# A fifth gather slot in the edge loop's row ring, with the two-deep buffers re-indexed by block number

A Trainium2 kernel in raw Bass, reviewed for correctness before it was run.

## The reference

~~~python
import numpy as np
import jax
import jax.numpy as jnp
def _softmax(x, axis=-1):
    return jax.nn.softmax(x, axis=axis)
def _gelu(x):
    return jax.nn.gelu(x, approximate=True)
def _silu(x):
    return jax.nn.silu(x)
def _sigmoid(x):
    return jax.nn.sigmoid(x)
def _layernorm(x, axis=-1, eps=1e-05):
    m = jnp.mean(x, axis=axis, keepdims=True)
    v = jnp.var(x, axis=axis, keepdims=True)
    return (x - m) / jnp.sqrt(v + eps)
def _scatter_add(tgt, idx, src, axis=0):
    return tgt.at[idx].add(src)
def _segment_sum(src, seg, n):
    return jax.ops.segment_sum(src, seg, n)
kernel_name = 'mk_gps_d1_gnn_r8_977a46'
def setup_inputs(seed: int=0):
    np.random.seed(seed)
    _w = jnp.asarray
    def _rec_inputs():
        import jax
        import jax.numpy as jnp
        _gk = jax.random.key(seed)
        x = -0.0003713 + 1 * jax.random.normal(jax.random.fold_in(_gk, 1), (6250, 256), jnp.float32)
        _s = jax.random.randint(jax.random.fold_in(_gk, 2), (100000,), 0, 6250, jnp.int32)
        _d = jax.random.randint(jax.random.fold_in(_gk, 3), (100000,), 0, 6250, jnp.int32)
        _loop = jnp.arange(6250, dtype=jnp.int32)
        src = jnp.concatenate([_s, _d, _loop])
        dst = jnp.concatenate([_d, _s, _loop])
        _o = jnp.argsort(dst, stable=True)
        src = src[_o]
        dst = dst[_o]
        return (x, src, dst)
    x, src, dst = _rec_inputs()
    def _L0_gnn_setup():
        import jax, jax.numpy as jnp
        import numpy as np
        N_NODES = 6250
        N_EDGES = 100000
        IN_DIM = 256
        HEADS = 4
        F_HEAD = 64
        NEG_SLOPE = 0.2
        key = jax.random.key(seed)
        k1, k2, k3, k4, k5 = jax.random.split(key, 5)
        x = jax.random.normal(k1, (N_NODES, IN_DIM), dtype=jnp.float32)
        edge_index = jax.random.randint(k2, (2, N_EDGES), 0, N_NODES, dtype=jnp.int64)
        scale = 1.0 / np.sqrt(IN_DIM)
        W = jax.random.normal(k3, (HEADS, IN_DIM, F_HEAD), dtype=jnp.float32) * scale
        att_src = jax.random.normal(k4, (HEADS, F_HEAD), dtype=jnp.float32) * scale
        att_dst = jax.random.normal(k5, (HEADS, F_HEAD), dtype=jnp.float32) * scale
        bias = jnp.zeros((HEADS * F_HEAD,), dtype=jnp.float32)
        return {'x': x, 'edge_index': edge_index, 'W': W, 'att_src': att_src, 'att_dst': att_dst, 'bias': bias}
    _L0_gnn_all = _L0_gnn_setup()
    _L0_gnn_in = {k: v for k, v in _L0_gnn_all.items() if k in ('W', 'att_src', 'att_dst', 'bias')}
    del _L0_gnn_all
    def _L0_mix_setup():
        import jax, jax.numpy as jnp
        import numpy as np
        DIM = 256
        HEADS = 4
        DIM_HEAD = 32
        NUM_MEM = 4
        HIDDEN = HEADS * DIM_HEAD
        SCALE = DIM_HEAD ** (-0.5)
        def rmsnorm(x, g):
            n = jnp.linalg.norm(x, axis=-1, keepdims=True)
            return x / jnp.maximum(n, 1e-12) * g * x.shape[-1] ** 0.5
        key = jax.random.key(seed)
        ks = jax.random.split(key, 8)
        B, N = (4, 2048)
        return {'x': jax.random.normal(ks[0], (B, N, DIM), jnp.float32), 't': jax.random.normal(ks[1], (B,), jnp.float32), 'w_qkv': jax.random.normal(ks[2], (DIM, 3 * HIDDEN), jnp.float32) * 0.02, 'mem_kv': jax.random.normal(ks[3], (2, HEADS, DIM_HEAD, NUM_MEM), jnp.float32), 'w_out': jax.random.normal(ks[4], (HIDDEN, DIM), jnp.float32) * 0.02, 'b_out': jnp.zeros((DIM,), jnp.float32), 'g_out': jnp.ones((DIM,), jnp.float32), 'g_pre': jnp.ones((DIM,), jnp.float32)}
    _L0_mix_all = _L0_mix_setup()
    _L0_mix_in = {k: v for k, v in _L0_mix_all.items() if k in ('t', 'w_qkv', 'mem_kv', 'w_out', 'b_out', 'g_out', 'g_pre')}
    del _L0_mix_all
    def _L0_ffn_setup():
        import jax, jax.numpy as jnp
        import numpy as np
        E = 8
        K = 2
        D = 256
        H = 512
        DOUT = 256
        EPS = 1e-05
        key = jax.random.key(seed)
        ks = jax.random.split(key, 9)
        s = 0.02
        return {'x': jax.random.normal(ks[0], (4, 1024, D), jnp.float32), 'gamma': 1.0 + 0.05 * jax.random.normal(ks[1], (D,), jnp.float32), 'beta': 0.05 * jax.random.normal(ks[2], (D,), jnp.float32), 'Wr': 0.01 * jax.random.normal(ks[3], (D, E), jnp.float32), 'br': jnp.zeros((E,), jnp.float32), 'W1': s * jax.random.normal(ks[4], (E, D, H), jnp.float32), 'b1': s * jax.random.normal(ks[5], (E, H), jnp.float32), 'W2': s * jax.random.normal(ks[6], (E, H, DOUT), jnp.float32), 'b2': s * jax.random.normal(ks[7], (E, DOUT), jnp.float32)}
    _L0_ffn_all = _L0_ffn_setup()
    _L0_ffn_in = {k: v for k, v in _L0_ffn_all.items() if k in ('gamma', 'beta', 'Wr', 'br', 'W1', 'b1', 'W2', 'b2')}
    del _L0_ffn_all
    return {'x': x, 'src': src, 'dst': dst, 'L0_gnn_W': _L0_gnn_in['W'], 'L0_gnn_att_src': _L0_gnn_in['att_src'], 'L0_gnn_att_dst': _L0_gnn_in['att_dst'], 'L0_gnn_bias': _L0_gnn_in['bias'], 'L0_mix_t': _L0_mix_in['t'], 'L0_mix_w_qkv': _L0_mix_in['w_qkv'], 'L0_mix_mem_kv': _L0_mix_in['mem_kv'], 'L0_mix_w_out': _L0_mix_in['w_out'], 'L0_mix_b_out': _L0_mix_in['b_out'], 'L0_mix_g_out': _L0_mix_in['g_out'], 'L0_mix_g_pre': _L0_mix_in['g_pre'], 'L0_ffn_gamma': _L0_ffn_in['gamma'], 'L0_ffn_beta': _L0_ffn_in['beta'], 'L0_ffn_Wr': _L0_ffn_in['Wr'], 'L0_ffn_br': _L0_ffn_in['br'], 'L0_ffn_W1': _L0_ffn_in['W1'], 'L0_ffn_b1': _L0_ffn_in['b1'], 'L0_ffn_W2': _L0_ffn_in['W2'], 'L0_ffn_b2': _L0_ffn_in['b2']}
def reference(x, src, dst, L0_gnn_W, L0_gnn_att_src, L0_gnn_att_dst, L0_gnn_bias, L0_mix_t, L0_mix_w_qkv, L0_mix_mem_kv, L0_mix_w_out, L0_mix_b_out, L0_mix_g_out, L0_mix_g_pre, L0_ffn_gamma, L0_ffn_beta, L0_ffn_Wr, L0_ffn_br, L0_ffn_W1, L0_ffn_b1, L0_ffn_W2, L0_ffn_b2):
    import jax
    import jax.numpy as jnp
    def _L0_gnn_ref(x, edge_index, W, att_src, att_dst, bias):
        import jax, jax.numpy as jnp
        import numpy as np
        N_NODES = 6250
        N_EDGES = 100000
        IN_DIM = 256
        HEADS = 4
        F_HEAD = 64
        NEG_SLOPE = 0.2
        N = x.shape[0]
        H, Fh = att_src.shape
        loops = jnp.arange(N, dtype=edge_index.dtype)
        src = jnp.concatenate([edge_index[0], loops])
        dst = jnp.concatenate([edge_index[1], loops])
        h = jnp.einsum('nd,hdf->nhf', x, W)
        a_src = jnp.einsum('nhf,hf->nh', h, att_src)
        a_dst = jnp.einsum('nhf,hf->nh', h, att_dst)
        e = jax.nn.leaky_relu(a_src[src] + a_dst[dst], NEG_SLOPE)
        emax = jax.lax.stop_gradient(jax.ops.segment_max(e, dst, num_segments=N))
        ex = jnp.exp(e - emax[dst])
        denom = jax.ops.segment_sum(ex, dst, num_segments=N)
        alpha = ex / denom[dst]
        msg = h[src] * alpha[:, :, None]
        out = jax.ops.segment_sum(msg, dst, num_segments=N)
        return out.reshape(N, H * Fh) + bias
    def _L0_mix_ref(x, t, w_qkv, mem_kv, w_out, b_out, g_out, g_pre):
        import jax, jax.numpy as jnp
        import numpy as np
        DIM = 256
        HEADS = 4
        DIM_HEAD = 32
        NUM_MEM = 4
        HIDDEN = HEADS * DIM_HEAD
        SCALE = DIM_HEAD ** (-0.5)
        def rmsnorm(x, g):
            n = jnp.linalg.norm(x, axis=-1, keepdims=True)
            return x / jnp.maximum(n, 1e-12) * g * x.shape[-1] ** 0.5
        b, n, c = x.shape
        xn = rmsnorm(x, g_pre)
        qkv = xn @ w_qkv
        q, k, v = jnp.split(qkv, 3, axis=-1)
        def to_heads(z):
            return z.reshape(b, n, HEADS, DIM_HEAD).transpose(0, 2, 3, 1)
        q, k, v = map(to_heads, (q, k, v))
        mk = jnp.broadcast_to(mem_kv[0], (b, HEADS, DIM_HEAD, NUM_MEM))
        mv = jnp.broadcast_to(mem_kv[1], (b, HEADS, DIM_HEAD, NUM_MEM))
        k = jnp.concatenate([mk, k], axis=-1)
        v = jnp.concatenate([mv, v], axis=-1)
        q = jax.nn.softmax(q, axis=-2) * SCALE
        k = jax.nn.softmax(k, axis=-1)
        context = jnp.einsum('bhdn,bhen->bhde', k, v)
        out = jnp.einsum('bhde,bhdn->bhen', context, q)
        out = out.transpose(0, 3, 1, 2).reshape(b, n, HIDDEN)
        out = rmsnorm(out @ w_out + b_out, g_out)
        return out + x
    def _L0_ffn_ref(x, gamma, beta, Wr, br, W1, b1, W2, b2):
        import jax, jax.numpy as jnp
        import numpy as np
        E = 8
        K = 2
        D = 256
        H = 512
        DOUT = 256
        EPS = 1e-05
        mu = jnp.mean(x, axis=-1, keepdims=True)
        var = jnp.mean(jnp.square(x - mu), axis=-1, keepdims=True)
        xn = (x - mu) * jax.lax.rsqrt(var + EPS) * gamma + beta
        logits = jnp.einsum('bsd,de->bse', xn, Wr) + br
        top_vals, top_idx = jax.lax.top_k(logits, K)
        w = jax.nn.softmax(top_vals, axis=-1)
        w_full = jnp.einsum('bsk,bske->bse', w, jax.nn.one_hot(top_idx, E, dtype=w.dtype))
        y = jnp.zeros(x.shape[:-1] + (DOUT,), x.dtype)
        for e in range(E):
            h = jax.nn.gelu(jnp.einsum('bsd,dh->bsh', xn, W1[e]) + b1[e], approximate=False)
            y_e = jnp.einsum('bsh,hd->bsd', h, W2[e]) + b2[e]
            y = y + y_e * w_full[..., e, None]
        return y
    edge_index = jnp.stack([src, dst])
    xn = _layernorm(x, axis=-1)
    x = x + _L0_gnn_ref(xn, edge_index, L0_gnn_W, L0_gnn_att_src, L0_gnn_att_dst, L0_gnn_bias) + _L0_mix_ref(xn[None], L0_mix_t, L0_mix_w_qkv, L0_mix_mem_kv, L0_mix_w_out, L0_mix_b_out, L0_mix_g_out, L0_mix_g_pre)[0]
    x = x + _L0_ffn_ref(_layernorm(x, axis=-1)[None], L0_ffn_gamma, L0_ffn_beta, L0_ffn_Wr, L0_ffn_br, L0_ffn_W1, L0_ffn_b1, L0_ffn_W2, L0_ffn_b2)[0]
    return x
_drawn_inputs = setup_inputs
def setup_inputs(seed=0):
    import zlib
    import numpy as np
    out = dict(_drawn_inputs(seed))
    spreads = {'L0_gnn_bias': (0.0, 0.1),
     'L0_mix_b_out': (0.0, 0.1),
     'L0_mix_g_out': (1.0, 0.2),
     'L0_mix_g_pre': (1.0, 0.6),
     'L0_ffn_br': (0.0, 0.372)}
    factors = {'L0_gnn_att_dst': 4.807,
     'L0_mix_w_qkv': 8.0,
     'L0_mix_mem_kv': 8.0,
     'L0_mix_w_out': 8.0,
     'L0_ffn_gamma': 8.0,
     'L0_ffn_beta': 8.0,
     'L0_ffn_Wr': 3.463,
     'L0_ffn_b1': 22.9,
     'L0_ffn_b2': 8.0}
    for name, (base, spread) in spreads.items():
        noise = np.random.default_rng([zlib.crc32(name.encode()), seed]).standard_normal(out[name].shape)
        drawn = base * np.exp(spread * noise) if base else spread * noise
        out[name] = jnp.asarray(drawn.astype(out[name].dtype))
    for name, factor in factors.items():
        out[name] = (out[name] * factor).astype(out[name].dtype)
    return out
~~~

## The kernel before

This version passed the check below.

Parts that the change does not touch are left out, as marked.

~~~python
from contextlib import ExitStack
import concourse.bass as bass
from concourse import mybir
ALU = mybir.AluOpType
ACT = mybir.ActivationFunctionType
AX = mybir.AxisListType
F32 = mybir.dt.float32
I32 = mybir.dt.int32
P = 128
N_NODES = 6250
DIM = 256
TILES = -(-N_NODES // P)
N_PAD = TILES * P
LAST = N_NODES - (TILES - 1) * P
KC = DIM // P
G_HEADS = 4
F_HEAD = DIM // G_HEADS
HC = F_HEAD + 1
ROW = G_HEADS * HC + 2 * G_HEADS
SLOPE = 0.2
LN_EPS = 1e-5
N_EDGES = 206250
SUB = 4
BLOCK = SUB * P
BLOCKS = -(-N_EDGES // BLOCK)
WIN = 32
ACC_C = N_PAD // WIN + 1
REGION = 15600
WINDOWS = -(-N_NODES // WIN)
GUARD = 40.0
M_HEADS = 4
D_HEAD = 32
HID = M_HEADS * D_HEAD
N_MEM = 4
KV_W = 2 * HID + 4
EXPERTS = 8
FF = 512
FC = FF // P
MT = 2 * P
MOE_TILES = (2 * N_NODES + EXPERTS * (MT - 1)) // MT
GT = 7
CAP = N_PAD + MT
SIZES = [7, 7, 7, 7, 7, 7, 4, 3]
assert sum(SIZES) == TILES and max(SIZES) == GT
EARLY = len(SIZES) - 1
ROWS_U = 36
MROW = DIM + 4
TURNED = 5
TURN_U = 33
THIRDS = ((0, 3), (3, 5), (5, 7))
SUM_STEPS = tuple((1 + i) / 16 for i in range(8))
TILE_STEPS = tuple(1 + i / 8 for i in range(GT))
ROW_STEPS = (0,) + SUM_STEPS + TILE_STEPS + (4, 5, 5.3, 5.6) + tuple(range(6, TURN_U + 18))
SLOT = 5 * P
# ... lines 55 to 66 left out
def bcast(ap, axis, n):
# ... lines 68 to 70 left out
    return v.to_broadcast(shape)
def at(n, size=1):
    return bass.ds(n * size, size)
def gps_layer(nc, x, xT, src, dst, firsts, g_W, g_asrc, g_adst, g_bias, w_qkv, mem_kv, w_out, b_out, g_out, g_pre,
              gamma, beta, Wr, br, W1, b1, W2, b2, out):
    table = nc.dram_tensor("node_table", [N_PAD, ROW], F32)
    base_rows = nc.dram_tensor("base_rows", [N_PAD, DIM], F32)
    qkv_rows = nc.dram_tensor("qkv_rows", [N_PAD, KV_W + HID], F32)
    expert_in = nc.dram_tensor("expert_in", [EXPERTS * (CAP + MT), MROW], F32)
    y_rows = nc.dram_tensor("y_rows", [CARRIED * MT + P, DIM], F32)
    run_rows = nc.dram_tensor("run_rows", [GT * SLOT, MROW], F32)
    ctx = ExitStack()
    with ctx:
        def sb(name, shape, dt=F32, stack=ctx):
            return stack.enter_context(nc.sbuf_tensor(name, shape, dt))
# ... lines 86 to 109 left out
        ticks = ctx.enter_context(nc.semaphore("ticks"))
        added = ctx.enter_context(nc.semaphore("carry_added"))
        dve_steps = Own(None, ctx.enter_context(nc.semaphore("dve_steps")))
# ... lines 113 to 121 left out
        weights_in = ctx.enter_context(nc.semaphore("weights_in"))
# ... lines 123 to 139 left out
ROW_SEMS = ("row_in", "x1_ready", "x1_out", "var_ready", "dev_ready", "scale_ready", "n_ready", "n_ps", "nT_ready", "l_ps",
            "l_read", "picked", "counted", "exp_in", "exp_out", "routed", "sent", "ring_free")
TURN_SEMS = ("chosen", "turned", "turned_out", "run_in", "run_out", "h_in")
def row_semaphores(nc, ctx, tag):
    return {n: ctx.enter_context(nc.semaphore(f"{tag}_{n}")) for n in ROW_SEMS}
# ... lines 145 to 150 left out
EARLY_TILES = sum(SIZES[:EARLY])
MAIN_TURNED = sum(SIZES[:TURNED])
MAIN_SENT = sum(SIZES[TURNED:EARLY - 1])
HALF_RUNS = 8 * EXPERTS
EARLY_PAIRS = pairs_in(SIZES[:EARLY])
# ... lines 156 to 159 left out
ROWS_SIZE = 10460
def rows_part(g, sems, ps):
# ... lines 162 to 167 left out
    AW = G_HEADS * HC
    E = EXPERTS
# ... lines 170 to 201 left out
    def sums(eng, r, some=range(G_HEADS), runs_of=range(SUB)):
        for h in some:
            runs = acc3[h * WIN:(h + 1) * WIN, r.first * SUB:(r.first + r.gt) * SUB, :].rearrange("p (t c) f -> p t c f", c=SUB)
            for c in runs_of:
                eng.dma_start(a_all[c * WIN:(c + 1) * WIN, 0:r.gt, h * HC:(h + 1) * HC], runs[:, :, c, :]).then_inc(row_in, 16)
    part.sums = sums
    def sync(sp, r, u):
# ... lines 209 to 283 left out
    def scalar(act, r, u):
# ... lines 285 to 306 left out
        elif u == 10:
            act.wait_ge(var_ready, 2 * r.k + 2)
            act.activation(sdev_all[:, 0:n], mv_all[:, 0:n, 1], ACT.Sqrt, bias=eps2[:, 0:1], scale=1.0 + LN_EPS).then_inc(dev_ready, 1)
        for j in range(n)[2 * (u - 12):2 * (u - 11)] if u >= 12 else ():
            if j == 0:
                act.wait_ge(scale_ready, r.k + 1)
                act.wait_ge(ring_free, r.k + 1)
            act.activation(sent_rows[:, j, 0:DIM], x_all[:, j, :], ACT.Identity,
                           bias=shift_all[:, j:j + 1], scale=scale_all[:, j:j + 1]).then_inc(n_ready, 1)
        for j in pair(u, 14, r):
            act.wait_ge(n_ps, pair_end(j, r))
# ... lines 318 to 321 left out
        if u == 31:
            act.wait_ge(exp_in, r.k + 1)
            act.activation(t1_all[:, 0:n], t1_all[:, 0:n], ACT.Exp).then_inc(exp_out, 1)
        j = turn_half(r, u, 2)
        if j is not None:
# ... lines 327 to 329 left out
            if m >= 4 and c == 0:
                run_in[m % 4].wait(act, 16 * (m // 4))
            act.activation(sorted_rows[m % 4][:, c, :], ps[3][:, 0:MROW], ACT.Copy).then_inc(turned_out.sem, 1)
    part.scalar = scalar
    def tensor(pe, r, u):
        GE = r.gt * E
# ... lines 336 to 478 left out
CARRY = 7
LISTS = [CARRY, CARRY, CARRY, CARRY, 7, 4]
CARRIED = 4 * CARRY
KNOWN = sum(LISTS) - CARRIED
REST = MOE_TILES - CARRIED
LAST_LIST = REST - KNOWN
GATHERED_TILES = 5 * GT
ZERO_ROW = CARRIED * MT
LISTED = CARRIED // CARRY
PLACE_STEPS = EXPERTS * (LISTED + 1)
# ... lines 489 to 495 left out
def tile_list(dve, own, g, count, tiles, partial, parts=(0, 1)):
# ... lines 497 to 499 left out
    E = EXPERTS
# ... lines 501 to 517 left out
def rooms_left(dve, own, g, partial):
    taken, cap, done, unit, room, room_i, upto, coef = (g[k] for k in (
        "taken", "cap", "done", "unit", "room", "room_i", "upto", "coef"))
    E = EXPERTS
# ... lines 522 to 689 left out
    carried.vector = vector
    return carried
def main_stage(nc, g):
    acc, region, ident, ones, valid, spans, w_self, drep, bm, mask_te, spot, run_rows = (g[k] for k in (
        "acc", "region", "ident", "ones", "valid", "spans", "w_self", "drep", "bm", "mask_te", "spot", "run_rows"))
    table, base_rows, qkv_rows, expert_in = (g[k] for k in ("table", "base_rows", "qkv_rows", "expert_in"))
    before, token_i, token, rank_i, rank, cap_i, cap, taken, mask_et, wr, brow, affine, eps2 = (g[k] for k in (
        "before", "token_i", "token", "rank_i", "rank", "cap_i", "cap", "taken", "mask_et", "wr", "brow", "affine", "eps2"))
    b1T, ramp_i, ramp, unit, done, carry_e, carry_s = (g[k] for k in (
        "b1T", "ramp_i", "ramp", "unit", "done", "carry_e", "carry_s"))
    src_idx, dst_raw = g["src_idx"], g["dst_raw"]
    acc3 = acc[:, 0:ACC_C * HC].rearrange("p (c f) -> p c f", f=HC)
    LATE = ACC_C * HC
    x_all = acc[:, LATE:LATE + TILES * DIM].rearrange("p (t d) -> p t d", d=DIM)
    TAIL = 120 * HC
    SL, ML = 4, 4
    XG = 7
    X_GROUPS = TILES // XG
    XR = 4
    XT, XN = 3, 3
    SUMS_W = 2 * HC
    A0 = 4
    K0 = A0 + TILES + 4
    B0 = K0 + 4
    C0 = B0 + 18
    C_STEP = 8
    BASE_AT = 8 + XG
    FREE_FROM = C0 + C_STEP * (X_GROUPS - 1) + BASE_AT + XG + 2
    FREE_FROM += (-FREE_FROM) % SUB
    CARRY_AT, CARRY_STEP = BLOCKS - 146, 5
    STARTS = [FREE_FROM + d for d in (0, 36, 72, 108, 144, 197)]
    AT = {0: 0, 4: 9, 5: 10, 5.3: 11, 5.6: 12, 6: 13, 7: 14, 8: 15, 9: 16, 10: 16, 11: 17}
# ... lines 722 to 725 left out
    TURN_AT = AT[TURN_U]
    STEPS, RUN_STEPS = {}, {}
# ... lines 728 to 733 left out
    QUICK = STARTS[-1] + 33
# ... lines 735 to 740 left out
    SENDS = {}
# ... lines 742 to 803 left out
    EARLY_END, LAST_END = 2 * GT * SUB * HC, LATE + TILES * DIM
# ... lines 805 to 811 left out
    PLACES_END = last_at[0]
# ... lines 813 to 839 left out
    TURNED_X = XN * KC * XG * P
# ... lines 841 to 856 left out
    HALF = (BLOCKS + 1) // 2
    dif, bad, badc = (after_x(1, HALF * SUB)[:, 0, :] for _ in range(3))
    first_of, early_of = after_x(1, BLOCKS)[:, 0, :], after_x(1, BLOCKS)[:, 0, :]
    with ExitStack() as ctx:
        def sem(name):
            return ctx.enter_context(nc.semaphore(name))
        def sb(name, shape, dt=F32):
            return ctx.enter_context(nc.sbuf_tensor(name, shape, dt))
        def pb(name):
            return ctx.enter_context(nc.psum_tensor(name, [P, 512], F32))
# ... lines 867 to 886 left out
        XT_BEFORE = [len(range(i, X_GROUPS, XN)) if i < XN else 0 for i in range(XT)]
# ... lines 888 to 913 left out
        N_LOADS = KC + 3
# ... lines 915 to 930 left out
        MIX_LOADS, ROW_LOADS = 8, 5 + FC
        g["edge_buffers"].update(mix_loads=mix_loads, MIX_LOADS=MIX_LOADS, x_in=x_in, smax_T=smax_T, gdiag=gdiag, gmax_ps=gmax_ps, smax_ready=smax_ready)
        NOTES_AT, FIRST_AT = STARTS[4] + 50, STARTS[5] + 45
        noted_ps, blank_ready, blank_out = Since(smax_T, 1), Since(gmax_ps, 1), Since(x_in[0], 16)
        C_LAST = C0 + C_STEP * (X_GROUPS - 1)
        def ex_ps(s):
            return ps_p[s % 2][:, SUMS_W:SUMS_W + SUB * G_HEADS].rearrange("p (j h) -> p j h", h=G_HEADS)
        def carry_at(n, v):
# ... lines 939 to 1058 left out
        def _(pool):
            pool.memset(ident[:, :], 0.0).then_inc(own_p, 1)
            pool.memset(ones[:, :], 1.0).then_inc(consts, 1)
            pool.memset(valid[:, :], 1.0).then_inc(own_p, 1)
# ... lines 1063 to 1069 left out
            pool.affine_select(out=bm, in_=bm, compare_op=ALU.is_ge, fill=0.0, base=0,
                               pattern=[[-WIN, SUB], [0, 8]], channel_multiplier=1).then_inc(own_p, 1)
            pool.wait_ge(own_p, 4)
            pool.affine_select(out=bm, in_=bm, compare_op=ALU.is_ge, fill=0.0, base=WIN - 1,
                               pattern=[[WIN, SUB], [0, 8]], channel_multiplier=-1).then_inc(consts, 1)
            pool.memset(src_idx[:, BLOCKS * SUB:], 0).then_inc(consts, 1)
            pool.iota(win_i, [[1, WIN]], base=0, channel_multiplier=0).then_inc(consts, 1)
            pool.iota(part_i, [[0, 1]], base=0, channel_multiplier=1).then_inc(consts, 1)
            pool.memset(qkv[:, :, KV_W + HID - 4:], 1.0).then_inc(consts, 1)
# ... lines 1079 to 1087 left out
            pool.affine_select(out=before[:, :], in_=before[:, :], compare_op=ALU.is_gt, fill=0.0, base=0,
                               pattern=[[1, P]], channel_multiplier=-1).then_inc(consts, 1)
            pool.dma_start(w_q[:, :, :], g["w_qkv"].rearrange("(c p) n -> p c n", p=P)).then_inc(mix_loads, 16)
            pool.dma_start(gpre[:, :], g["g_pre"]).then_inc(mix_loads, 16)
            pool.dma_start(bias_row[:, :], g["g_bias"].partition_broadcast(P)).then_inc(mix_loads, 16)
            for i, a in enumerate((g["b_out"], g["g_out"])):
                pool.dma_start(mix_rows[:, i, :], a.partition_broadcast(P)).then_inc(mix_loads, 16)
            pool.dma_start(w_o[:, :], g["w_out"]).then_inc(mix_loads, 16)
            pool.dma_start(mem_k[:, :], g["mem_kv"][0]).then_inc(mix_loads, 16)
            pool.dma_start(mem_v[:, 0:HID], g["mem_kv"][1]).then_inc(mix_loads, 16)
            for i in (X_GROUPS - 3, X_GROUPS - 2):
                pool.wait_ge(h_ps, XG * (i + 1))
                pool.memzero(xT_group[:, i % XN].rearrange("p c n -> p (c n)")).then_inc(zeroed, 1)
            pool.wait_ge(mix_loads, 16 * MIX_LOADS)
            pool.wait_ge(sd_ready, X_GROUPS)
            for i in range(2):
                pool.wait_ge(table_out[i], 16 * XG * ((X_GROUPS + 1 - i) // 2))
            def body(n, s):
                if not isinstance(n, int) or n >= SL:
                    pool.wait_ge(block_ps, n - (SL - 1))
                for j in range(SUB):
                    pool.indirect_dma_start(
                        out=rows[:, s, j, :], out_offset=None, in_=table[:, :],
                        in_offset=bass.IndirectOffsetOnAxis(ap=src_idx[:, n * SUB + j:n * SUB + j + 1], axis=0),
                    ).then_inc(gathered[s], 16)
            pool.wait_ge(src_in, 16)
            for n in range(SL):
# ... lines 1115 to 1121 left out
            for s in range(SL):
                pool.wait_ge(gathered[s], 64 * len(range(s, BLOCKS, SL)))
        @block.scalar
        def _(act):
# ... lines 1126 to 1128 left out
            def deviation(i):
                r = slice(i * XG, (i + 1) * XG)
                act.wait_ge(stats, i + 1)
                act.activation(s1[:, r], mv[:, r, 1], ACT.Sqrt, bias=eps[:, 0:1])
                act.activation(s2[:, r], mv[:, r, 1], ACT.Sqrt, scale=float(DIM)).then_inc(sqrts, 1)
            def table_rows(n):
                i, j = n // XG, n % XG
# ... lines 1136 to 1139 left out
                act.activation(hrow[:, i % 2, j, 0:G_HEADS * HC].rearrange("p (h f) -> p h f", f=HC)[:, :, 0:F_HEAD],
                               ps_x[n % 4][:, 0:DIM].rearrange("p (h f) -> p h f", f=F_HEAD), ACT.Copy,
                               scale=rstd[:, n:n + 1])
                act.activation(hrow[:, i % 2, j, G_HEADS * HC:], ps_x[n % 4][:, DIM:DIM + 12], ACT.Copy,
                               scale=rstd[:, n:n + 1]).then_inc(h_ready, 1)
            deviation(0)
            for n in range(TILES):
# ... lines 1147 to 1149 left out
                    act.wait_ge(scales, n // XG + 1)
                table_rows(n)
            act.memzero(xT_group[:, (X_GROUPS - 1) % XN].rearrange("p c n -> p (c n)")).then_inc(zeroed, 1)
            for c4 in range(SUB):
                act.wait_ge(drow_ps, c4 + 1)
                act.activation(drep[:, c4:ACC_C - 1:SUB, :], ps_x[c4][:, 0:TILES * 8].rearrange("p (t c) -> p t c", c=8),
                               ACT.Copy).then_inc(drep_ready, 1)
            act.wait_ge(dlog, 1)
            act.activation(w_self[:, :], small[:, 0, :], ACT.Exp).then_inc(self_done, 1)
            act.wait_ge(self_done, 1)
            act.wait_ge(here_ready, 1)
            act.memzero(acc[:, TAIL:LATE]).then_inc(zeroed, 1)
            def mask_copy(n, s):
                act.wait_ge(maskT_ps, n + 1)
                for k in range(2):
                    m = act.activation(maskT[:, s % 2, k, :], ps_s[s % 2][:, 0:P], ACT.Copy, scale=here[:, k, at(n)])
                m.then_inc(maskT_ready, 1)
            def own_heads(n, s):
                act.wait_ge(block_ps, n + 1)
                for h in (1, 3):
                    r = slice(h * WIN, (h + 1) * WIN)
                    m = act.activation(ps_p[s % 2][r, 0:HC], ps_p[s % 2][r, HC:2 * HC], ACT.Copy)
                m.then_inc(heads_ready, 1)
            def body(n, s, ahead=2):
                act.wait_ge(logits_ready, n + 1)
                act.activation(ex_ps(s), lg[:, s % 2], ACT.Exp).then_inc(ex_ready, 1)
                if n >= 1:
                    own_heads(n - 1, s + SL - 1)
                if ahead == 2 or n + 2 < BLOCKS:
                    mask_copy(n + 2, s + 2)
            def projections(n):
                a = n - A0
                if 0 <= a < TILES:
                    act.wait_ge(scales, X_GROUPS + 1)
                    if a >= XR:
                        act.wait_ge(a_base, a - XR + 1)
                    act.activation(xr[:, a % XR, :], x_all[:, a, :], ACT.Identity,
                                   bias=r_bias[:, a:a + 1], scale=un_scale[:, a:a + 1]).then_inc(a_xr, 1)
                a = n - A0 - 2
                if 0 <= a < TILES:
                    act.wait_ge(a_qkv_ps, a + 1)
                    if a >= 2:
                        act.wait_ge(qkv_out[a % 2], 16 * (a // 2))
                        k_seen.wait(act, a - 1)
                    act.activation(qkv[:, a % 2, 0:3 * HID], ps_x[2 + a % 2][:, 0:3 * HID], ACT.Copy,
                                   scale=r_scale[:, a:a + 1]).then_inc(a_qkv, 1)
            def keys(n):
                b = step(n, B0 + 1)
                if b is not None:
                    act.wait_ge(k_shift, b + 1)
                    act.activation(kv_in[:, b % 2, :, 0:HID], kv_in[:, b % 2, :, 0:HID], ACT.Exp).then_inc(k_exp, 1)
                    if b == X_GROUPS - 1:
                        act.activation(mem_k[:, :], mem_k[:, :], ACT.Exp).then_inc(k_exp, 1)
            def mixing(n):
                i = group_at(n, C0 + 1)
                if i is not None:
                    act.wait_ge(q_shift, i + 1)
                    act.activation(q_in[:, i % 2], q_in[:, i % 2], ACT.Exp).then_inc(q_exp, 1)
                ij = tile_at(n, C0 + 5)
                if ij:
                    m = ij[0] * XG + ij[1]
                    act.wait_ge(qT_ps, m + 1)
                    if m >= 2:
                        act.wait_ge(o_ps, m - 1)
                    act.activation(qT[:, m % 2, :], ps_x[m % 2][:, 0:P], ACT.Copy).then_inc(qT_ready, 1)
                ij = tile_at(n, C0 + 7)
                if ij:
                    i, j = ij
                    act.wait_ge(o_ps, i * XG + j + 1)
                    if j == 0 and i >= 2:
                        act.wait_ge(mix_ready, (i - 1) * XG)
                    act.activation(mixed[:, i % 2, j, :], ps_x[3][:, 0:DIM], ACT.Copy).then_inc(o_copied, 1)
                i = group_at(n, C0 + 7 + XG)
                if i is not None:
# ... lines 1224 to 1243 left out
        def _(pe):
# ... lines 1245 to 1260 left out
                                  start=c == 0, stop=c == KC - 1)
                m.then_inc(h_ps, 1)
            pe.wait_ge(smax_ready, 1)
            pe.transpose(ps_p[0][0:G_HEADS, 0:P], small[:, 7, 0:G_HEADS], ident[:, :]).then_inc(smax_T, 1)
            pe.wait_ge(bases_f_ready, 1)
            pe.matmul(ps_s[0][:, 0:BLOCKS], ones[0:1, :], bases_f[0:1, 1, :], start=True, stop=True).then_inc(bases_ps, 1)
            pe.wait_ge(gdiag, 1)
            pe.matmul(ps_p[1][:, 0:G_HEADS], ones[0:G_HEADS, :], tmp[0:G_HEADS, 128:128 + G_HEADS],
                      start=True, stop=True).then_inc(gmax_ps, 1)
            pe.wait_ge(drow_ready, 1)
            for c4 in range(SUB):
                pe.matmul(ps_x[c4][:, 0:TILES * 8], spread[:, c4 * P:(c4 + 1) * P], drow,
                          start=True, stop=True).then_inc(drow_ps, 1)
            def turn(n, s):
                pe.wait_ge(mask_ready, n + 1)
                pe.transpose(ps_s[s % 2][:, 0:P], mask[:, n % ML].rearrange("p j w -> p (j w)"), ident[:, :]).then_inc(maskT_ps, 1)
            def node_logits(n, s):
                pe.wait_ge(maskT_ready, n + 1)
                for k in range(2):
                    m = pe.matmul(ps_s[s % 2][:, 2 * P:2 * P + SUB * 8], maskT[:, s % 2, k, :],
                                  dsel[:, n % ML, k].rearrange("p j c -> p (j c)"), start=k == 0, stop=k == 1)
                m.then_inc(dlog_ps, 1)
            def body(n, s, ahead=2):
                if ahead == 2 or n + 1 < BLOCKS:
                    node_logits(n + 1, s + 1)
                if ahead == 2 or n + 2 < BLOCKS:
                    pe.wait_ge(logits_ready, n + 1)
                    turn(n + 2, s + 2)
                pe.wait_ge(w_ready, n + 1)
                if n >= 2:
                    pe.wait_ge(block_done, n - 1)
                for j in range(SUB):
                    for i in range(2):
                        m = pe.matmul(ps_p[s % 2][i * 2 * WIN:(i + 1) * 2 * WIN, 0:SUMS_W],
                                      wts[:, s % 2, j, 2 * i:2 * i + 2].rearrange("p h w -> p (h w)"),
                                      rows[:, s, j, i * SUMS_W:(i + 1) * SUMS_W], start=j == 0, stop=j == SUB - 1)
                m.then_inc(block_ps, 1)
            def projections(n):
                if n == A0 - 2:
                    pe.wait_ge(wq_ready, 1)
                    column_sums(ps_x[0][:, 0:3 * HID], w_q)
                a = n - A0 - 1
                if 0 <= a < TILES:
                    pe.wait_ge(xT_in[a % XT], 16 * (XT_BEFORE[a % XT] + a // XT + 1))
                    if a >= 2:
                        pe.wait_ge(a_qkv, a - 1)
                    else:
                        pe.wait_ge(wq_ready, 2)
                    for c in range(KC):
                        m = pe.matmul(ps_x[2 + a % 2][:, 0:3 * HID], xT_tiles[:, a % XT, c, :], w_q[:, c, :],
                                      start=c == 0, stop=c == KC - 1)
                    m.then_inc(a_qkv_ps, 1)
            def keys(n):
                if n == K0:
                    kmax_ready.wait(pe, 1)
                    pe.transpose(ps_x[0][:, 0:P], kmb[:, :], ident[:, :]).then_inc(kmax_T, 1)
                elif n == K0 + 2:
                    pe.wait_ge(kdiag, 1)
# ... lines 1319 to 1338 left out
                elif n == B0 + 17:
                    pe.wait_ge(c_ready, 1)
                    pe.transpose(ps_x[0][:, 0:P], cmat[:, :], ident[:, :]).then_inc(cT_ps, 1)
                elif n == B0 + 19:
                    pe.wait_ge(cT_ready, 1)
                    pe.matmul(ps_x[1][:, 0:DIM], cT[:, :], w_o[:, :], start=True, stop=True).then_inc(m_ps, 1)
            def mixing(n):
                ij = tile_at(n, C0 + 4)
                if ij:
# ... lines 1348 to 1352 left out
                    else:
                        pe.wait_ge(m_ready, m)
                    pe.transpose(ps_x[m % 2][:, 0:P], q_in[:, i % 2, j, :], ident[:, :]).then_inc(qT_ps, 1)
                ij = tile_at(n, C0 + 6)
                if ij:
# ... lines 1358 to 1388 left out
        def _(dve):
# ... lines 1390 to 1495 left out
            dve.wait_ge(dst_in, 16)
            own.do(dve.tensor_scalar(dst_f.bitcast(I32), dst_raw[:, 0:BLOCKS * SUB], WIN - 1, None, ALU.bitwise_and))
            own.do(dve.tensor_copy(r0, dst_f.bitcast(I32)))
            own.do(dve.tensor_copy(dst_f, dst_raw[:, 0:BLOCKS * SUB]))
            own.do(dve.scalar_tensor_tensor(out=r0, in0=dst_f, scalar=-float(N_NODES), in1=r0, op0=ALU.add, op1=ALU.max))
            dve.wait_ge(bases_ps, 1)
            own.do(dve.tensor_scalar(here[:, 0, :], ps_s[0][:, 0:BLOCKS], own_row[:, 0:1], None, ALU.is_le))
            own.do(dve.tensor_scalar(here[:, 1, :], here[:, 0, :], -1.0, 1.0, ALU.mult, ALU.add))
            dve.sem_inc(here_ready, 1)
            dve.wait_ge(drep_ready, SUB)
            for i in range(2):
                dve.wait_ge(table_out[i], 16 * XG * ((X_GROUPS + 1 - i) // 2))
            def prepare(n):
                own.step(dve.tensor_tensor(mask[:, n % ML], bcast(rel[:, bass.ds(n * SUB, SUB)], 2, WIN), bcast(win, 1, SUB),
                                           ALU.is_equal))
                c = dve.value_load(column[0:1, at(n)], min_val=0, max_val=ACC_C - 2)
                own.do(dve.tensor_tensor(dsel[:, n % ML], bcast(bm, 1, 2), bcast(drep[:, bass.ds(c, 2), :], 2, SUB), ALU.mult))
                dve.sem_inc(mask_ready, 1)
            def logits(n, s):
                dve.wait_ge(gathered[s], slot_count(n, s, 64, SL))
                dve.wait_ge(dlog_ps, n + 1)
                d8 = ps_s[s % 2][:, 2 * P:2 * P + SUB * 8].rearrange("p (j c) -> p j c", c=8)
                own.do(dve.tensor_tensor(z, rows[:, s, :, G_HEADS * HC:ROW], d8, ALU.add))
                dve.tensor_tensor(lg[:, s % 2], z[:, :, 0:4], z[:, :, 4:8], ALU.max).then_inc(logits_ready, 1)
            def weigh(n, s):
                dve.wait_ge(ex_ready, n + 1)
                if not isinstance(n, int) or n >= 2:
                    dve.wait_ge(block_ps, n - 1)
                dve.tensor_tensor(wts[:, s % 2], bcast(mask[:, n % ML], 2, G_HEADS), bcast(ex_ps(s), 3, WIN), ALU.mult).then_inc(w_ready, 1)
            def accumulate(n, s):
                c = dve.value_load(column[0:1, at(n)], min_val=0, max_val=ACC_C - 2)
                dve.wait_ge(heads_ready, n + 1)
                dve.wait_ge(block_done, n)
                for k in range(2):
                    a = acc3[:, bass.ds(c + k, 1), :].squeeze(1)
                    m = dve.scalar_tensor_tensor(out=a, in0=ps_p[s % 2][:, 0:HC], scalar=here[:, k, at(n)], in1=a,
                                                 op0=ALU.mult, op1=ALU.add)
                    if k == 0:
                        own.step(m)
                m.then_inc(block_done, 1)
            def body(n, s, ahead=3):
                more = ahead == 3 or n + 3 < BLOCKS
                logits(n, s)
                if more:
                    prepare(n + 3)
                weigh(n, s)
                if n >= 1:
                    accumulate(n - 1, (s + SL - 1) % SL)
            for n in range(3):
                prepare(n)
            dve.wait_ge(mix_loads, 16 * MIX_LOADS)
            dve.wait_ge(zeroed, 4)
            def projections(n):
# ... lines 1549 to 1761 left out
def any_order_stage(nc, g):
# ... lines 1763 to 1767 left out
    with ExitStack() as ctx:
        ps_p = ctx.enter_context(nc.psum_tensor("ps_ap", [P, 512], F32))
        ps_s = ctx.enter_context(nc.psum_tensor("ps_as", [P, 512], F32))
# ... lines 1771 to 1773 left out
        GATHERED = 64 * len(range(0, BLOCKS, e["SL"]))
        own_v, any_done = (ctx.enter_context(nc.semaphore("any_" + n)) for n in ("own_v", "done"))
        summed = e["sems"]["block_done"]
        ps_x = [ctx.enter_context(nc.psum_tensor(f"ps_ax{i}", [P, 512], F32)) for i in range(4)]
# ... lines 1778 to 1826 left out
        def _(pool):
            def once(n):
                pool.wait_ge(indexed, n + 1)
                pool.sem_inc(ticks, 1)
                for j in range(SUB):
                    pool.indirect_dma_start(
                        out=rows[:, 0, j, :], out_offset=None, in_=table[:, :],
                        in_offset=bass.IndirectOffsetOnAxis(ap=idx[:, j:j + 1], axis=0)).then_inc(gathered, 16)
            def rest():
                for k in range(TURNED, EARLY - 1):
# ... lines 1837 to 1841 left out
        def _(act):
            def once(n):
                act.wait_ge(summed, n * WINDOWS + (BLOCKS + 1))
                act.activation(idx[:, 0:SUB], src_idx[:, at(n, SUB)], ACT.Copy).then_inc(indexed, 1)
            def body(m, n, v):
                act.wait_ge(mask_ps, m + (BLOCKS + 1))
                act.activation(maskT[:, 0, 0, :], ps_s[:, 0:P], ACT.Copy).then_inc(mask_back, 1)
                act.wait_ge(lg_ready, m + (BLOCKS + 1))
                act.activation(ex[:, 0], lg[:, 0], ACT.Exp).then_inc(ex_ready, 1)
            def rest():
                def round_of(k):
# ... lines 1853 to 1862 left out
        def _(pe):
            def body(m, n, v):
                pe.wait_ge(masked, m + (BLOCKS + 1))
                pe.transpose(ps_s[:, 0:P], mask[:, 0].rearrange("p j w -> p (j w)"), ident[:, :]).then_inc(mask_ps, 1)
                pe.wait_ge(mask_back, m + (BLOCKS + 1))
                pe.matmul(ps_s[:, 2 * P:2 * P + SUB * 8], maskT[:, 0, 0, :], dsel[:, 0, 0].rearrange("p j c -> p (j c)"),
                          start=True, stop=True).then_inc(dlog_ps, 1)
                pe.wait_ge(w_ready, m + (BLOCKS + 1))
                for j in range(SUB):
                    for h in range(G_HEADS):
# ... lines 1873 to 1890 left out
        def _(dve):
            own = Own(dve, own_v)
            OWN = 3
            outside = dve.value_load(spans[0:1, 0:1], min_val=0, max_val=N_EDGES)
            with dve.If(outside > 0):
# ... lines 1896 to 1900 left out
                with dve.Fori(0, BLOCKS) as n:
# ... lines 1902 to 1905 left out
                    with dve.Fori(0, WINDOWS) as v:
# ... lines 1907 to 1910 left out
                        dve.tensor_tensor(mask[:, 0], bcast(rel[:, bass.ds(n * SUB, SUB)], 2, WIN), bcast(win, 1, SUB),
                                          ALU.is_equal).then_inc(masked, 1)
                        dve.wait_ge(gathered, n * 64 + (GATHERED + 64))
                        dve.wait_ge(dlog_ps, m + (BLOCKS + 1))
                        d8 = ps_s[:, 2 * P:2 * P + SUB * 8].rearrange("p (j c) -> p j c", c=8)
                        own.do(dve.tensor_tensor(z, rows[:, 0, :, G_HEADS * HC:ROW], d8, ALU.add))
                        dve.tensor_tensor(lg[:, 0], z[:, :, 0:4], z[:, :, 4:8], ALU.max).then_inc(lg_ready, 1)
                        dve.wait_ge(ex_ready, m + (BLOCKS + 1))
                        dve.tensor_tensor(wts[:, 0], bcast(mask[:, 0], 2, G_HEADS), bcast(ex[:, 0], 3, WIN),
                                          ALU.mult).then_inc(w_ready, 1)
                        dve.wait_ge(sum_ps, m + (BLOCKS + 1))
                        a = acc3[:, at(v), :].squeeze(1)
                        dve.tensor_tensor(a, a, ps_p[:, 0:HC], ALU.add).then_inc(summed, 1)
                        assert own.k == OWN, own.k
                dve.wait_ge(summed, WINDOWS * BLOCKS + (BLOCKS + 1))
# ... lines 1926 to 1952 left out
def tail_stage(nc, g):
# ... lines 1954 to 1957 left out
    T = REST
    XS = 3
    WS = 4
    YS = 6
    MS = YS + 3
    GS = 7
    GATHERS_IN = [2] * GATHERED_TILES
# ... lines 1965 to 1972 left out
    PE_UP = {4: (15,), 5: (19,), 6: (31,)}
    PE_DOWN = {3: (13,), 4: (17,)}
    ACT_STEPS = {3: (10, 12, 13, 14), 4: (18,), 6: (31,)}
    DVE_ROWS = {2: (7, 8), 3: (11,), 4: (16,), 5: (20, 29), 6: (32,)}
    DVE_RESULT = {1: (5,), 2: (9,), 5: (30,), 6: (33,)}
    SENDS_AT = 5
    PADS_AT = 7
# ... lines 1980 to 1986 left out
    with ExitStack() as ctx:
        def sb(name, shape, dt=F32):
            return ctx.enter_context(nc.sbuf_tensor(name, shape, dt))
        def sem(name):
            return ctx.enter_context(nc.semaphore(name))
        def pb(name):
            return ctx.enter_context(nc.psum_tensor(name, [P, 512], F32))
# ... lines 1994 to 2004 left out
        EARLY_SUMS = GATHERED_TILES * DIM
        IN_ACC = (last.first * SUB * HC - EARLY_SUMS) // (2 * DIM)
        early = acc[:, 0:EARLY_SUMS].rearrange("p (t d) -> p t d", d=DIM)
        spare = [g["place_buffers"]["end"]]
        def after_rows(n, dt=F32):
# ... lines 2010 to 2012 left out
            return v if dt == F32 else v.bitcast(dt)
        second = [after_rows(DIM) for _ in range(5)] + [carve(DIM) for _ in range(GS - 5)]
        y_at = g["place_buffers"]["y_at"]
        ye = [acc[:, EARLY_SUMS + i * 2 * DIM:EARLY_SUMS + (i + 1) * 2 * DIM] for i in range(IN_ACC)]
        ye += [after_rows(2 * DIM)] + [carve(2 * DIM) for _ in range(YS - IN_ACC - 1)]
        ye = [v.rearrange("p (s d) -> p s d", s=2) for v in ye]
        b1s = sb("b1s", [P, MS, FC + 1])
        choice = sb("choice", [P, MS, 2, 3])
        gates = sb("gates", [P, MS, 2])
        rows_of = sb("rows_of", [P, MS, 2], I32)
        ps_x, ps_rows = pb("ps_ex"), pb("ps_rows")
        ps_y, ps_u = [pb(f"ps_ey{i}") for i in range(2)], [pb(f"ps_eu{i}") for i in range(4)]
        part = rows_part(g, row_semaphores(nc, ctx, "last"), [None, None, None, ps_rows])
        pads_out, pads_ready, pad_consts = sem("pads_out"), sem("pads_ready"), sem("pad_consts")
        old = g["edge_buffers"]
        y_in = [Since(old["gathered"][i], 64 * len(range(i, BLOCKS, old["SL"]))) for i in (1, 2, 3)]
        y_in += [Since(old["mix_loads"], 16 * old["MIX_LOADS"])] + [Since(sem(f"y_in{i}"), 0) for i in range(GS - 4)]
        early_done, sum_done = Since(old["gdiag"], 1), Since(old["smax_ready"], 1)
        sums = region[:, 0:GATHERED_TILES * DIM].rearrange("p (i t d) -> p i t d", t=GT, d=DIM)
        xe_in = [sem(f"xe_in{i}") for i in range(XS)]
        w_in = [Since(old["x_in"][1 + i], 16) for i in range(WS)]
        (xe_ps, meta_ready, xeT_ready, up_ps, hid_ready, down_ps, ye_ready, added) = (
            sem(n) for n in ("xe_ps", "meta_ready", "xeT_ready", "up_ps", "hid_ready", "down_ps", "ye_ready", "added"))
        out_done = Since(weights_in, 16)
        xe_loads = [len(range(i, T, XS)) - (i < 2) for i in range(XS)]
        w_loads = [len(range(i, T, WS)) - (i < 1) for i in range(WS)]
        sums_in = [Since(xe_in[i], 16 * xe_loads[i]) for i in range(XS)]
        sums_in += [Since(w_in[i].sem, w_in[i].base + 32 * w_loads[i]) for i in range(GATHERED_TILES // GT - XS)]
        block = ctx.enter_context(nc.Block())
        def pads(eng, half):
            for e in range(half * EXPERTS // 2, (half + 1) * EXPERTS // 2):
                v = eng.value_load(pad_at[0:1, e:e + 1], min_val=0, max_val=EXPERTS * CAP - MT)
# ... lines 2045 to 2093 left out
        def _(pool):
# ... lines 2095 to 2098 left out
            def early_rows(t):
                if t >= GS:
                    early_done.wait(pool, t - GS + 1)
                for c in range(2 - GATHERS_IN[t], 2):
                    pool.indirect_dma_start(
                        out=second[t % GS] if c else early[:, t, :], out_offset=None, in_=y_rows[:, :],
                        in_offset=bass.IndirectOffsetOnAxis(ap=y_at[:, c, t:t + 1], axis=0)).then_inc(y_in[t % GS].sem, 16)
            def result(n):
                pool.wait_ge(ye_ready, n + 1)
# ... lines 2108 to 2195 left out
        def _(dve):
# ... lines 2197 to 2225 left out
            def early_sum(t):
                y_in[t % GS].wait(dve, 16 * sum(GATHERS_IN[t % GS:t + 1:GS]))
                dve.tensor_tensor(early[:, t, :], early[:, t, :], second[t % GS], ALU.add).then_inc(early_done.sem, 1)
            rows_back(0)
            summed = 0
# ... lines 2231 to 2259 left out
_INS = ["x", "xT", "src", "dst", "firsts", "g_W", "g_asrc", "g_adst", "g_bias", "w_qkv", "mem_kv", "w_out", "b_out", "g_out",
        "g_pre", "gamma", "beta", "Wr", "br", "W1", "b1", "W2", "b2"]
def kernel(x, src, dst, L0_gnn_W, L0_gnn_att_src, L0_gnn_att_dst, L0_gnn_bias, L0_mix_t, L0_mix_w_qkv, L0_mix_mem_kv,
# ... lines 2263 to 2281 left out
    for name in _INS:
        a = _np.ascontiguousarray(values[name])
        arrays[f"in_{name}_dram"] = a
        args.append(nc.dram_tensor(f"in_{name}_dram", a.shape, _mybir.dt.from_np(a.dtype), kind="ExternalInput").ap())
    args.append(nc.dram_tensor("out_0_dram", (N_NODES, DIM), _mybir.dt.float32, kind="ExternalOutput").ap())
# ... lines 2287 to 2290 left out
~~~

## The change

The edge loop gathers node-table rows by indirect DMA into a ring of `SL` slots. The ring grows from four slots to five so that Pool can run one block further ahead of the matmuls. An odd ring length breaks the link between slot parity and block parity, so the two-deep buffers (`ps_p`, `ps_s`, `maskT`, `wts`, `lg`) are to be selected by block number `n` instead of slot `s`. `REGION` grows to hold the extra slot, and the tail stage takes the fifth `gathered` semaphore in place of one it used to allocate.

~~~diff
--- before.py
+++ after.py
@@ -24,9 +24,9 @@
 BLOCK = SUB * P
 BLOCKS = -(-N_EDGES // BLOCK)
 WIN = 32
 ACC_C = N_PAD // WIN + 1
-REGION = 15600
+REGION = 16684
 WINDOWS = -(-N_NODES // WIN)
 GUARD = 40.0
 M_HEADS = 4
 D_HEAD = 32
@@ -701,9 +701,9 @@
     acc3 = acc[:, 0:ACC_C * HC].rearrange("p (c f) -> p c f", f=HC)
     LATE = ACC_C * HC
     x_all = acc[:, LATE:LATE + TILES * DIM].rearrange("p (t d) -> p t d", d=DIM)
     TAIL = 120 * HC
-    SL, ML = 4, 4
+    SL, ML = 5, 4
     XG = 7
     X_GROUPS = TILES // XG
     XR = 4
     XT, XN = 3, 3
@@ -1161,19 +1161,19 @@
             act.memzero(acc[:, TAIL:LATE]).then_inc(zeroed, 1)
             def mask_copy(n, s):
                 act.wait_ge(maskT_ps, n + 1)
                 for k in range(2):
-                    m = act.activation(maskT[:, s % 2, k, :], ps_s[s % 2][:, 0:P], ACT.Copy, scale=here[:, k, at(n)])
+                    m = act.activation(maskT[:, n % 2, k, :], ps_s[n % 2][:, 0:P], ACT.Copy, scale=here[:, k, at(n)])
                 m.then_inc(maskT_ready, 1)
             def own_heads(n, s):
                 act.wait_ge(block_ps, n + 1)
                 for h in (1, 3):
                     r = slice(h * WIN, (h + 1) * WIN)
-                    m = act.activation(ps_p[s % 2][r, 0:HC], ps_p[s % 2][r, HC:2 * HC], ACT.Copy)
+                    m = act.activation(ps_p[n % 2][r, 0:HC], ps_p[n % 2][r, HC:2 * HC], ACT.Copy)
                 m.then_inc(heads_ready, 1)
             def body(n, s, ahead=2):
                 act.wait_ge(logits_ready, n + 1)
-                act.activation(ex_ps(s), lg[:, s % 2], ACT.Exp).then_inc(ex_ready, 1)
+                act.activation(ex_ps(n), lg[:, n % 2], ACT.Exp).then_inc(ex_ready, 1)
                 if n >= 1:
                     own_heads(n - 1, s + SL - 1)
                 if ahead == 2 or n + 2 < BLOCKS:
                     mask_copy(n + 2, s + 2)
@@ -1272,13 +1272,13 @@
                 pe.matmul(ps_x[c4][:, 0:TILES * 8], spread[:, c4 * P:(c4 + 1) * P], drow,
                           start=True, stop=True).then_inc(drow_ps, 1)
             def turn(n, s):
                 pe.wait_ge(mask_ready, n + 1)
-                pe.transpose(ps_s[s % 2][:, 0:P], mask[:, n % ML].rearrange("p j w -> p (j w)"), ident[:, :]).then_inc(maskT_ps, 1)
+                pe.transpose(ps_s[n % 2][:, 0:P], mask[:, n % ML].rearrange("p j w -> p (j w)"), ident[:, :]).then_inc(maskT_ps, 1)
             def node_logits(n, s):
                 pe.wait_ge(maskT_ready, n + 1)
                 for k in range(2):
-                    m = pe.matmul(ps_s[s % 2][:, 2 * P:2 * P + SUB * 8], maskT[:, s % 2, k, :],
+                    m = pe.matmul(ps_s[n % 2][:, 2 * P:2 * P + SUB * 8], maskT[:, n % 2, k, :],
                                   dsel[:, n % ML, k].rearrange("p j c -> p (j c)"), start=k == 0, stop=k == 1)
                 m.then_inc(dlog_ps, 1)
             def body(n, s, ahead=2):
                 if ahead == 2 or n + 1 < BLOCKS:
@@ -1290,10 +1290,10 @@
                 if n >= 2:
                     pe.wait_ge(block_done, n - 1)
                 for j in range(SUB):
                     for i in range(2):
-                        m = pe.matmul(ps_p[s % 2][i * 2 * WIN:(i + 1) * 2 * WIN, 0:SUMS_W],
-                                      wts[:, s % 2, j, 2 * i:2 * i + 2].rearrange("p h w -> p (h w)"),
+                        m = pe.matmul(ps_p[n % 2][i * 2 * WIN:(i + 1) * 2 * WIN, 0:SUMS_W],
+                                      wts[:, n % 2, j, 2 * i:2 * i + 2].rearrange("p h w -> p (h w)"),
                                       rows[:, s, j, i * SUMS_W:(i + 1) * SUMS_W], start=j == 0, stop=j == SUB - 1)
                 m.then_inc(block_ps, 1)
             def projections(n):
                 if n == A0 - 2:
@@ -1513,16 +1513,16 @@
                 dve.sem_inc(mask_ready, 1)
             def logits(n, s):
                 dve.wait_ge(gathered[s], slot_count(n, s, 64, SL))
                 dve.wait_ge(dlog_ps, n + 1)
-                d8 = ps_s[s % 2][:, 2 * P:2 * P + SUB * 8].rearrange("p (j c) -> p j c", c=8)
+                d8 = ps_s[n % 2][:, 2 * P:2 * P + SUB * 8].rearrange("p (j c) -> p j c", c=8)
                 own.do(dve.tensor_tensor(z, rows[:, s, :, G_HEADS * HC:ROW], d8, ALU.add))
-                dve.tensor_tensor(lg[:, s % 2], z[:, :, 0:4], z[:, :, 4:8], ALU.max).then_inc(logits_ready, 1)
+                dve.tensor_tensor(lg[:, n % 2], z[:, :, 0:4], z[:, :, 4:8], ALU.max).then_inc(logits_ready, 1)
             def weigh(n, s):
                 dve.wait_ge(ex_ready, n + 1)
                 if not isinstance(n, int) or n >= 2:
                     dve.wait_ge(block_ps, n - 1)
-                dve.tensor_tensor(wts[:, s % 2], bcast(mask[:, n % ML], 2, G_HEADS), bcast(ex_ps(s), 3, WIN), ALU.mult).then_inc(w_ready, 1)
+                dve.tensor_tensor(wts[:, n % 2], bcast(mask[:, n % ML], 2, G_HEADS), bcast(ex_ps(n), 3, WIN), ALU.mult).then_inc(w_ready, 1)
             def accumulate(n, s):
                 c = dve.value_load(column[0:1, at(n)], min_val=0, max_val=ACC_C - 2)
                 dve.wait_ge(heads_ready, n + 1)
                 dve.wait_ge(block_done, n)
@@ -2024,10 +2024,10 @@
         ps_y, ps_u = [pb(f"ps_ey{i}") for i in range(2)], [pb(f"ps_eu{i}") for i in range(4)]
         part = rows_part(g, row_semaphores(nc, ctx, "last"), [None, None, None, ps_rows])
         pads_out, pads_ready, pad_consts = sem("pads_out"), sem("pads_ready"), sem("pad_consts")
         old = g["edge_buffers"]
-        y_in = [Since(old["gathered"][i], 64 * len(range(i, BLOCKS, old["SL"]))) for i in (1, 2, 3)]
-        y_in += [Since(old["mix_loads"], 16 * old["MIX_LOADS"])] + [Since(sem(f"y_in{i}"), 0) for i in range(GS - 4)]
+        y_in = [Since(old["gathered"][i], 64 * len(range(i, BLOCKS, old["SL"]))) for i in range(1, 5)]
+        y_in += [Since(old["mix_loads"], 16 * old["MIX_LOADS"])] + [Since(sem(f"y_in{i}"), 0) for i in range(GS - 5)]
         early_done, sum_done = Since(old["gdiag"], 1), Since(old["smax_ready"], 1)
         sums = region[:, 0:GATHERED_TILES * DIM].rearrange("p (i t d) -> p i t d", t=GT, d=DIM)
         xe_in = [sem(f"xe_in{i}") for i in range(XS)]
         w_in = [Since(old["x_in"][1 + i], 16) for i in range(WS)]
~~~

## The check

The check is the build for the chip, then a run in the instruction-level simulator with its race detector on. The run must end, and the outputs must be finite and agree with the reference within bounds. The ways it can end:

A. it passes
B. a data race: two accesses to the same memory (SBUF, PSUM or DRAM) that nothing orders, a PSUM bank conflict among them
C. a semaphore race: a wait that different increments can meet, or an increment or clear that is not ordered with a wait and can change what the wait sees
D. deadlock or hang: instructions wait on each other for ever, whether the build finds the cycle, the simulator stops, or the run times out
E. NaN or inf turns up in an output or on the way
F. wrong values: finite, but they differ from the reference by more than the check allows
G. a read of memory that was never written or still holds another tile's data, or an access out of bounds
H. the build refuses the kernel: no space, an operand or instruction that the hardware rules do not allow, or a check of the builder such as low-precision accumulation
I. the chip stops the program with an error

## The review, before the run

**Ring slots.** Pool overwrites slot `n % 5` after `pool.wait_ge(block_ps, n - (SL - 1))`, now `n - 4`. That means blocks 0 to n-5 have left PE. Block n-5 is the last user of the slot, and its DVE read in `logits` precedes its `w_ready`. Safe.

**Gather counts.** Each visit adds 4 × 16 = 64 to `gathered[s]`, and `slot_count(n, s, 64, SL)` and the final Pool wait both take `SL`. The any-order stage computes `GATHERED` from `e["SL"]`, giving 64 × 81 for slot 0. Safe.

**Tail semaphores.** `y_in` has 4 + 1 + 2 = 7 = `GS` entries. Each base is `64 * len(range(i, BLOCKS, old["SL"]))`, which matches what the ring leaves. Safe.

**Space.** One slot is `SUB * ROW` = 4 × 268 = 1072 floats and `REGION` grows by 1084. That covers the slot, but total SBUF use cannot be added up from the visible lines. A small build risk remains.

**Two-deep buffers.** With `SL` = 4, `s % 2` equalled `n % 2`. With `SL` = 5 they agree only for n % 10 in 0..4, so every use must switch to `n`.
- PE: `turn`, `node_logits` and the block sums use `n % 2`.
- ACT: `mask_copy`, `own_heads`, the Exp input and `ex_ps(n)` use `n`.
- DVE: `logits` and `weigh` use `n`.
- DVE: `accumulate` still reads `in0=ps_p[s % 2][:, 0:HC]`. It is called as `accumulate(n - 1, (s + SL - 1) % SL)`, so its `s` is (n-1) % 5.

**First bad trip.** Blocks 0 to 4 agree. In DVE `body(6, 1)` the call is `accumulate(5, 0)`, which reads `ps_p[0]`. PE put block 5 into `ps_p[5 % 2]` = `ps_p[1]`, and ACT's `own_heads(5)` also worked on `ps_p[1]`. So `accumulate(5)` reads the bank that holds block 4 and is about to receive block 6.

**What orders PE's block 6 against that read.** PE `body(6)` writes `ps_p[0]` after `pe.wait_ge(w_ready, 7)` and `pe.wait_ge(block_done, 5)`.
- `w_ready` reaches 7 at `weigh(6)`, which DVE issues before `accumulate(5)`.
- `block_done` at 5 means `accumulate(0..4)` only.
- PE's other waits, for `node_logits(7)` and `turn(8)`, depend on mask copies, `prepare(8)` and `logits(6)`, all earlier than `accumulate(5)`.
- In the other direction, `accumulate(5)` waits for `heads_ready` ≥ 6 and `block_done` ≥ 5. Neither requires PE's block 6 to have finished.

Nothing orders PE's eight matmuls into `ps_p[0][:, 0:SUMS_W]` against the DVE read of `ps_p[0][:, 0:HC]`. They overlap in columns 0 to 64 on all 128 partitions. They also overlap in time, because both become ready once `weigh(6)` ends. The Trainium skill's PSUM page says a TensorE write and a VectorE read in the same bank and quadrant collide with no arbitration.

The old protocol was sound because `accumulate(n-1)` read the opposite bank from the one PE was filling. The stale index removes exactly that separation.

**Values.** Had nothing detected the race, 200 of the 403 blocks (n % 10 in 5..9) would add a neighbouring block's sums to the wrong window. The output would be wrong by far more than rounding. The race occurs around the sixth block, long before outputs are compared.

**Other outcomes.** Semaphore totals do not depend on the bank chosen, so no hang follows. The misread bank was written by block 4, so an unwritten read is unlikely. Operand shapes and dtypes are unchanged.

Least trusted place: `ps_p[s % 2]` in `accumulate`.

Chances: A 2%, B 82%, C 2%, D 1%, E 1%, F 5%, G 2%, H 4%, I 1%.

Forecast: B.

## The result

The version failed with a data race.

~~~text
PsumBankConflict: PSUM bank conflict (core 0): DVE READ(ps_p0) and the earlier PE WRITE(ps_p0) both use PSUM bank 2, partitions 0-31, and nothing orders them: the earlier instruction is PE instruction #189 and engine DVE is only synchronized with PE instructions through #179. Two engines may not access one 2048-byte PSUM bank within the same 32-partition quadrant at the same time, reads included and whether or not their bytes overlap (here partitions 0-63 on PE and 0-127 on DVE): the bank is one single-ported RAM per partition and the hardware does not arbitrate. On trn2 the NEFF runs to completion and NRT reports TRAINIUM_NC_ERROR_TYPE_PSUM_COLLISION (NRT_EXEC_COMPLETED_WITH_ERR, code 1004), a colliding read can return corrupted data and a colliding Activation or DVE write is mostly dropped; measured for every pairing of a PE write, an Activation read or write and a DVE read or write in one block, clean across quadrants and across banks. Order the two with a semaphore wait, or put them on different banks. (neuron-cc's scheduler fences such pairs, in a pass concourse does not run; Tile serializes the accesses to each PSUM bank.)
Prior Instruction I-19842 :  PE Matmult out=[dt.float32@ps_p0_set:[[512, 64], [1, 130]]] in=[dt.float32@region_set+1608:[[16684, 128], [1, 130]], dt.float32@region_set+6896:[[16684, 128], [1, 64]]] start_tensor_calc=False stop_tensor_calc=False tile_size=(128, 64) tile_position=(0, 0) 
Current Instruction I-28925 : DVE TensorScalarPtr out=[dt.float32@acc_set:R[DVE_tmp_28923][[25349, 128], [1, 65]]] in=[dt.float32@ps_p0_set:[[512, 128], [1, 65]], dt.float32@region_set+9401:[[16684, 128], [1, 1]], dt.float32@acc_set:R[DVE_tmp_28923][[25349, 128], [1, 65]]] op0=AluOpType.mult reverse0=False op1=AluOpType.add reverse1=False apply_transpose=False is_tensor_scalar_addr=False is_scalar_tensor_tensor=True is_tensor_tensor_scan=False negate_second_output=False  update:S[dve_steps]++1
~~~

## The repair

A later version passed the same check. Against the failing version:

~~~diff
--- before.py
+++ after.py
@@ -1522,19 +1522,19 @@
                 if not isinstance(n, int) or n >= 2:
                     dve.wait_ge(block_ps, n - 1)
                 dve.tensor_tensor(wts[:, n % 2], bcast(mask[:, n % ML], 2, G_HEADS), bcast(ex_ps(n), 3, WIN), ALU.mult).then_inc(w_ready, 1)
             def accumulate(n, s):
                 c = dve.value_load(column[0:1, at(n)], min_val=0, max_val=ACC_C - 2)
                 dve.wait_ge(heads_ready, n + 1)
                 dve.wait_ge(block_done, n)
                 for k in range(2):
                     a = acc3[:, bass.ds(c + k, 1), :].squeeze(1)
-                    m = dve.scalar_tensor_tensor(out=a, in0=ps_p[s % 2][:, 0:HC], scalar=here[:, k, at(n)], in1=a,
+                    m = dve.scalar_tensor_tensor(out=a, in0=ps_p[n % 2][:, 0:HC], scalar=here[:, k, at(n)], in1=a,
                                                  op0=ALU.mult, op1=ALU.add)
                     if k == 0:
                         own.step(m)
                 m.then_inc(block_done, 1)
             def body(n, s, ahead=3):
                 more = ahead == 3 or n + 3 < BLOCKS
                 logits(n, s)
                 if more:
                     prepare(n + 3)
~~~

## Why

The change makes the ring odd: `SL, ML = 5, 4`. With four slots, `s % 2` and `n % 2` were always equal. With five they agree only when n % 10 is 0 to 4. Every two-deep buffer picked by `s % 2` therefore had to be selected by block number. One reader was left on the slot, in DVE's `accumulate`:

`in0=ps_p[s % 2][:, 0:HC]`

**First bad trip.** DVE `body(6, 1)` calls `accumulate(n - 1, (s + SL - 1) % SL)`, which is `accumulate(5, 0)`. It reads `ps_p[0]`. PE wrote block 5 into `ps_p[n % 2]`, which is `ps_p[1]`. `ps_p[0]` is the bank PE fills for block 6.

**What orders the two.**
- PE's block 6 waits for `w_ready` ≥ 7, which `weigh(6)` supplies before `accumulate(5)` is issued.
- It also waits for `block_done` ≥ 5, which only says that `accumulate(0..4)` are done.
- `accumulate(5)` waits for `heads_ready` ≥ 6. ACT gives that after `own_heads(5)`, which waited for `block_ps` ≥ 6. DVE is thus ordered behind PE only through the last matmul of block 5.

**The message agrees.** It pairs a DVE read of `ps_p0` ([1, 65] on 128 partitions) with a PE write of `ps_p0` on partitions 0-63.
- The moving operand is at `region_set+1608`. If `rows` starts the region, 1608 = 1072 + 2 × 268, which is slot 1, j = 2, i = 0. That fits `start_tensor_calc=False stop_tensor_calc=False`. Slot 1 with an even block number means n % 10 = 6, and block 6 is the first such block.
- The weights at 6896 fit too: 5 × 1072 for `rows`, plus 1280 for `mask`, `maskT` and `dsel` (512 + 512 + 256), plus 2 × 128 into `wts` buffer 0.
- On this reading #179 is the last matmul of block 5. The gap to #189 is filled by two matmuls of `projections`, two of `node_logits(7)`, one `turn(8)` and four of block 6, if waits are not numbered.

**The repair** changes one line: `ps_p[s % 2]` becomes `ps_p[n % 2]`. `accumulate(n)` now reads the bank PE wrote for block n. Block n+1 goes to the other bank. PE returns to this one, for block n+2, only after `pe.wait_ge(block_done, n - 1)`, which for that block means `accumulate(n)` has finished.

This cures the fault rather than silencing the check, because it also restores the right operand. The repaired version passed, values included. No other line of the change was touched, so `REGION`, the five-slot counts and the tail's `y_in` list are not part of the fault.

**Not settled.** The region layout and the placing of `projections` on PE are inferred from the offsets and counts. The message does not say why the checker named #189 rather than another matmul of the same block. The values the failing version would have produced were not run to the end.

## On a chip

Yes. The Trainium skill's PSUM page says that a TensorE write and a VectorE read in the same bank and quadrant at the same time are not arbitrated: the run completes with status 1004 and the read can return wrong data. By the code, the harm does not depend on a collision, because in half of every ten blocks `accumulate` takes its operand from the bank of a neighbouring block.

## The review in hindsight

The review was right in both cause and letter. The deciding step was to list every use of the two-deep buffers engine by engine and ask of each whether it had moved from `s` to `n`; that left `accumulate` as the one still on `s % 2`.

It then counted the call arguments, finding that `accumulate(5, 0)` reads `ps_p[0]` while block 5 is in `ps_p[1]`. It checked both directions of ordering through `w_ready`, `block_done` and `heads_ready`. That check separated a data race from wrong values, which would otherwise have been the natural guess for a wrong bank index. The message and the one-line repair confirm the place.

Two sentences were looser than the code. It says that both sides become ready once `weigh(6)` ends, but `accumulate(5)` also waits for ACT's `own_heads(5)`; the missing order, not that timing, makes the race. It gives one formula for the base of each `y_in` entry, which holds for the four `gathered` entries only. The count of 200 affected blocks is correct arithmetic, but its effect on the output was not run.

## What to carry to other kernels

When a ring changes length, find every index derived from its slot number, above all `s % 2` used for buffers that are not part of the ring, and check each on the first trip where slot and block parity part. Producer and consumers of a double buffer must select the same half for the same block, on every engine, and successive blocks must alternate halves; `s % 2` on every engine would not do that here, since slot 4 is followed by slot 0 and both are even. A single consumer on the wrong half can be a race and not only a wrong value, because the existing semaphores order accesses on the assumption that the two engines are in opposite banks.
